# A change to a kernel

A Trainium2 kernel in raw Bass. Each change is traced through the code before it is run; then its result is given, and at the end why.

## The inputs

From the reference program:

~~~python
kernel_name = 'mk_adaln_d1_jaxref_r8_b6ec93'
~~~

The reference program's inputs, by name, type and shape:

~~~text
L0_attn_x: float32 [1, 2048, 128]
L0_attn_Wq: float32 [128, 1024]
L0_attn_bq: float32 [1024]
L0_attn_Wk: float32 [128, 256]
L0_attn_bk: float32 [256]
L0_attn_Wv: float32 [128, 256]
L0_attn_bv: float32 [256]
L0_attn_Wo: float32 [1024, 128]
L0_attn_bo: float32 [128]
L0_ffn_gate: float32 [128, 8]
L0_ffn_experts_w1: float32 [8, 128, 512]
L0_ffn_experts_w2: float32 [8, 512, 128]
L0_ffn_experts_w3: float32 [8, 128, 512]
L0_c: float32 [1, 128]
L0_wmod: float32 [128, 768]
~~~

## The kernel

This version passes the check below. Parts that the changes do not touch are left out, as marked.

~~~python
from contextlib import ExitStack
import numpy as np
import concourse.bass as bass
from concourse import mybir
ALU = mybir.AluOpType
ACT = mybir.ActivationFunctionType
AX = mybir.AxisListType
F32 = mybir.dt.float32
F32R = mybir.dt.float32r
BF16 = mybir.dt.bfloat16
P = 128
BANK = 512
HEAD = 64
HALF = HEAD // 2
LN_EPS = 1e-5
GATE_FLOOR = 0.25
MASKED = -1e30
FAR = 3e38
ROPE_BASE = 10000.0
def rotary_tables(tokens):
    inv_freq = (1.0 / np.float32(ROPE_BASE) ** (np.arange(0, HEAD, 2, dtype=np.float32) / np.float32(HEAD)))
    angle = np.arange(tokens, dtype=np.float32)[:, None] * inv_freq.astype(np.float32)[None, :]
    cos, sin = np.cos(angle).astype(np.float32), np.sin(angle).astype(np.float32)
    return cos, np.concatenate([-sin, sin], 1)
def by_partition(table):
    return np.ascontiguousarray(table.reshape(-1, P, table.shape[1]).transpose(1, 0, 2).reshape(P, -1))
def constants(tokens):
    cos, sin = rotary_tables(tokens)
    row, col = np.arange(P)[:, None], np.arange(P)[None, :]
    return {
        "k_cos": by_partition(cos),
        "k_sin": by_partition(sin),
        "k_ident": np.eye(P, dtype=np.float32),
        "k_causal": np.stack([np.where(col <= row, 0.0, MASKED), np.where(row <= col, 0.0, MASKED)], 1)
        .astype(np.float32),
    }
def block_kernel(nc, x_in, Wq, bq, Wk, bk, Wv, bv, Wo, bo, gate, w1, w2, w3, c, wmod,
                 cos, sin, ident_in, causal_in, out):
    T, E = x_in.shape[1], x_in.shape[2]
    GROUPS = Wk.shape[1] // HEAD
    QH = Wq.shape[1] // HEAD // GROUPS
    PAIRS = QH // 2
    TILES = T // P
    QK = (QH + 1) * HEAD
    QKV = QK + HEAD
    NX, INNER = w1.shape[0], w1.shape[2]
    IT = INNER // P
    SLOT_TILES = 2 * TILES + NX - 1
    SLOT_QUADS, Y_ROWS = 4, 16
    ROW = E + 4
    W_FIRST, W_STEP, FIRST, TOKEN = range(E, ROW)
    Y_SPACE = 3 * T + SLOT_TILES * P
    TB = BANK // P
    SCORE_BANKS, RING_BANKS, KEY_SLOTS = 2, 4, 5
    CHUNKS = TILES // TB
    LEAD = 2 * TB
    EARLY, EARLY_LOWS, LOW_ROWS = TILES - TB, 6, 9
    EARLY_SLOTS = (2 * EARLY * P - NX * (P - 1) + P - 1) // P // TB * TB
    SCALE = float(HEAD) ** -0.5
    assert E == P and SCALE == 0.125 and QH == 4
    PAIR_STEPS = range(CHUNKS * PAIRS)
    N_J = CHUNKS * PAIRS
    LAST = GROUPS * N_J - 1
    def together(J, q, r):
        return q == J % N_J // PAIRS and 2 * (TB - r) <= TB
    def score_step(J, q, r, m):
        return "s", J, q, r, 0 if together(J, q, r) else m
    def weight(x):
        if x[0] in ("s", "max"):
            _, J, m, t, b = x if x[0] == "max" else (x[0], x[1], x[4], x[3], x[2])
            part = 1.0 if b < J % N_J // PAIRS else ((t + 1) if x[0] == "max" else (TB - t)) / TB
            if x[0] == "s" and together(J, b, t):
                part *= 2
            return part * (3.78 if x[0] == "max" else 2.0)
        if x[0] == "gap":
            return x[1]
        return {"pv": 2.1, "qmax": 1.5, "proj": 3.0, "low": 3.0, "qk": 3.5, "poolsum": 0.01, "maxed": 0.25,
                "diagsum": 3.3, "quadsum": 0.01, "sum": 2.8, "rowsum": 12.6, "norm": 2.8, "modulation": 0.01, "norm_x": 0.01, "turn_x": 2.0,
                "out": 8.0, "ln_stats": 1.0, "ln_scale": 1.0, "ln_turn": 2.0, "ln_dev": 0.01, "router": 4.0, "route_exp": 0.01, "count": 4.0, "rowpart": 0.01, "send": 1.0,
                "weights": 1.0}[x[0]]
    def maxima(J, m):
        return [("max", J, m, t, b) for t in range(TB) for b in range(J % N_J // PAIRS + 1)] + [("maxed", J, m)]
    def max_steps(J):
        first, second = maxima(J, 0), maxima(J, 1)
        return first + second[:3] + [("qmax", J, 0)] + second[3:]
    def parts(ch):
        i = ch * TB
        return [("proj", i), ("proj", i + 1), ("low", i), ("proj", i + 2), ("low", i + 1), ("proj", i + 3),
                ("low", i + 2), ("low", i + 3)]
    def turned(ch):
        return [("qk", ch * TB + t) for t in range(TB)]
    def tail_steps(J):
        steps = [("sum", J, m, piece) for m in range(2) for piece in range(3)]
        steps += [("rowsum", J), ("norm", J)]
        return steps + ([("out", J // PAIRS)] if J % PAIRS == PAIRS - 1 else [])
    def diag_steps(J):
        if J // PAIRS == CHUNKS - 1:
            return [("diagsum", J, m, part) for m in range(2) for part in range(2)]
        return [("poolsum", J, m, J // PAIRS) for m in range(2)]
    main = []
    starts, pending = [], []
    for J in PAIR_STEPS:
        starts.append(len(main))
        for q in range(J // PAIRS + 1):
            for r in range(TB):
                main += [("s", J, q, r, 0)] + [("s", J, q, r, 1)] * (not together(J, q, r))
                if q < J // PAIRS and r % 2 == 0:
                    main.append(("gap", 2.1 * len(pending)))
                else:
                    main += pending
                    pending = []
                if r == (1 if q < J // PAIRS else 0) and q > 1:
                    if q < CHUNKS - 1:
                        main += [("poolsum", J, m, q - 1) for m in range(2)]
                    else:
                        main += [("quadsum", J, m, q - 1, part) for m in range(2) for part in range(TB)]
                pending.append(("pv", J, q, r))
    starts.append(len(main))
    before = np.cumsum([0.0] + [weight(x) for x in main])
    begin = [float(before[k]) for k in starts]
    begin += [begin[-1] + x for x in begin[1:3]]
    paired = [k for k in range(1, len(main)) if main[k][0] == main[k - 1][0] == "pv"]
    for k in paired:
        before[k] = before[k - 1]
    def place(items, lo, hi):
        at = [begin[int(x)] + (x % 1) * (begin[int(x) + 1] - begin[int(x)]) for x in (lo, hi)]
        ends = np.cumsum([weight(x) for x in items])
        return [(at[0] + (at[1] - at[0]) * float(end - weight(x) / 2) / float(ends[-1]), x)
                for x, end in zip(items, ends)]
    def merge(*placed):
        return [x for _, x in sorted((y for items in placed for y in items), key=lambda y: y[0])]
    end = N_J
    side = [
        place(turned(2), 2.59, 3.05), place(parts(3), 3.23, 4.08),
# ... lines 135 to 137 left out
        place(diag_steps(6) + tail_steps(6), 7.0, 7.48),
    ] + [place([("qmax", J, 1)], J - 0.03, J - 0.02) for J in range(2, N_J)]\
      + [place(diag_steps(J), J + 1.02, J + 1.1) for J in range(5)]\
      + [place(tail_steps(J), J + 1.36, J + 2.02) for J in range(5)]
# ... lines 142 to 162 left out
    ]
    last_pair = [
        place(diag_steps(5), 6.03, 6.06), place(tail_steps(5), 6.08, 6.36),
        place([("ln_stats", 0)], 6.4, 6.41), place([("ln_dev", 0)], 6.5, 6.51), place([("ln_scale", 0)], 6.52, 6.53),
        place([("ln_turn", r) for r in range(CHUNKS - 1)], 6.62, 6.68),
        place([("router", 0)], 6.72, 6.73), place([("route_exp", 0)], 6.8, 6.81), place([("count", 0)], 6.82, 6.83),
        place([("send", t) for t in range(EARLY)], 6.85, 7.6),
        place([("weights", e) for e in range(EARLY_LOWS)], 7.5, 7.88),
        [(begin[end] + 5e-4, ("weights", e)) for e in range(EARLY_LOWS, NX)],
        [(begin[end] + 1e-3, x) for x in (("rowsum", end - 1), ("norm", end - 1))],
    ]
    ROWPARTS = {("pv", end - 1, 3, 1): (0, 1), ("pv", end - 1, 3, 2): (2, 3, TB, TB + 1, TB + 2), ("pv", end - 1, 3, 3): (TB + 3,)}
    def sums_of_last(order):
        kept = []
        for p, x in order:
            if x[0] in ("poolsum", "quadsum") and x[1] == end - 1:
                continue
            kept.append((p, x))
            if x[0] == "pv" and x[1] == end - 1 and x[2] in (1, 2):
                kept += [(p, ("quadsum", end - 1, m, x[2], x[3])) for m in range(2)]
            kept += [(p, ("rowpart", end - 1, k)) for k in ROWPARTS.get(x, ())]
        return kept
    def group_order(*more):
        return [y for items in ([(float(b), x) for b, x in zip(before, main) if x[0] != "gap"], [(begin[end], x) for x in pending],
                                *side, *more) for y in items]
    def of_group(order, g):
        per_group = {"proj": TILES, "low": TILES, "qk": TILES, "out": CHUNKS}
        alone = ("modulation", "norm_x", "turn_x", "ln_stats", "ln_scale", "ln_dev", "ln_turn", "router", "route_exp", "count", "send",
                 "weights")
        return [x if x[0] in alone else (x[0], x[1] + g * per_group.get(x[0], N_J)) + x[2:] for x in order]
    lead_in = []
    for k in range(TB + 2):
        lead_in += lead[k]
        if k == 1:
            lead_in.append(("modulation", 0))
        if k > 1:
            lead_in += [("max", 0, m, k - 2, 0) for m in range(2)]
    lead_in += [(kind, 0, m) for kind in ("maxed", "qmax") for m in range(2)]
    steps = of_group(lead_in, 0)
    placed = []
    for g in range(GROUPS):
        begun = second_chunk if g else opening
        order = group_order(*begun, *next_group) if g < GROUPS - 1 else sums_of_last(group_order(*begun, *last_pair))
        at = [(p + g * begin[end], x) for (p, _), x in zip(order, of_group([x for _, x in order], g))]
        placed.append(at)
    steps += merge(*placed)
    SCORES, RING, AV = 0, 2, 6
    class Counts:
        def __init__(self, order):
            self.order = order
            self.at = {}
            number = {}
            for x in order:
                self.at[x] = number.setdefault(x[0], 0)
                number[x[0]] += 1
            self.number = number
            self.slot_at, self.engine_of = {}, []
            for x in order:
                for key, engine in {
                    "proj": [(x, "dve")], "qk": [(("q",) + x[1:], "act"), (("k",) + x[1:], "act")],
                    "max": [(x, "dve")], "qmax": [(x, "act")], "rowsum": [(x, "dve")] if x[1] < LAST else [], "rowpart": [(("rowsum", x[1]), "dve")] if x[0] == "rowpart" and x[2] == 0 else [],
                    "out": [(x, "dve")], "turn_x": [(x, "act")], "ln_turn": [(x, "act")], "router": [(x, "dve")], "count": [(x, "dve")],
                }.get(x[0], []):
                    self.slot_at[key] = len(self.engine_of)
                    self.engine_of.append(engine)
            self.vector_links = sum((x[0] == "maxed" and x[1] % N_J >= PAIRS)
                                    + (x[0] == "sum" and x[1] % N_J not in range(PAIRS) and x[3] == 1)
                                    + 2 * (x[0] == "rowsum")
                                    for x in order)
            held = [self.slot_at["rowsum", J] for J in (LAST - 1, LAST)]
            assert held == [len(self.engine_of) - 2, len(self.engine_of) - 1]
            self.lent = [held[0] - SCORE_BANKS + b for b in range(SCORE_BANKS)]
            self.last_scores = self.at["s", LAST, 0, 0, 0]
            assert RING_BANKS == 2 * SCORE_BANKS and self.last_scores % SCORE_BANKS == 0
        def score_bank(self, x):
            k = self.at[x]
            if k < self.last_scores + SCORE_BANKS or (k - self.last_scores) % RING_BANKS < SCORE_BANKS:
                return SCORES + k % SCORE_BANKS
            return RING + self.lent[k % SCORE_BANKS] % RING_BANKS
        def scores_before(self, x):
            k = self.at[x]
            if k < self.last_scores + SCORE_BANKS:
                return k - SCORE_BANKS
            return k - RING_BANKS if k >= self.last_scores + RING_BANKS else None
        def emptied(self, key):
            n = self.slot_at[key]
            return self.engine_of[n], self.engine_of[:n + 1].count(self.engine_of[n])
    def local(J):
        return J % N_J // PAIRS
    QUADS = 7
    quad_of, quad_owner = {}, []
    for x in steps:
        if x[0] == "s" and x[3] == 0:
            _, J, q, _, m = x
            if q < local(J) or q == 0:
                quad_of[J, m, q] = len(quad_owner)
                quad_owner.append((J, m, q))
    def acc_quad(J, m):
        return quad_of[J, m, max(local(J) - 1, 0)] % QUADS
    with ExitStack() as ctx:
        def sb(name, shape, dt=F32):
            return ctx.enter_context(nc.sbuf_tensor(name, shape, dt))
        def sem(name):
            return ctx.enter_context(nc.semaphore(name))
        PS = ctx.enter_context(nc.psum_tensor("PS", [P, 8, BANK], F32))
        ident = sb("ident", [P, P])
        ident16 = sb("ident16", [P, P], BF16)
        causal16 = sb("causal16", [P, 2, P], BF16)
        lower = sb("lower", [P, TILES * (P + HALF + HEAD) + 2 * GROUPS * QKV + 6 * QK])
        lower_at = [0]
        def in_lower(*shape):
            at = lower_at[0]
            lower_at[0] += int(np.prod(shape))
            view = lower[:, at:lower_at[0]]
            return view if len(shape) == 1 else view.rearrange("p (a b) -> p a b", a=shape[0])
        hT = in_lower(TILES, P)
        wqkv, bqkv = in_lower(GROUPS, QKV), in_lower(GROUPS, QKV)
        cos_sb, sin_sb = in_lower(TILES, HALF), in_lower(TILES, HEAD)
        qkv_sb, rotated = in_lower(2, QK), in_lower(2, QK)
        rot_cos, rot_sin = in_lower(QK), in_lower(QK)
        raw = lower[:, 0:NX * 2 * INNER].rearrange("p (x a n) -> p x a n", x=NX, a=2)
        returned = lower[:, 0:2 * TILES * E].rearrange("p (c t e) -> p c t e", c=2, e=E)
        wo_sb = sb("wo_sb", [P, GROUPS, PAIRS, E])
        c_sb = sb("c_sb", [P, 1])
        ones = sb("ones", [P, HEAD])
        gate_sb = sb("gate_sb", [P, NX])
        modcol = sb("modcol", [P, 4])
        gates = sb("gates", [P, 2, E])
        XA = sb("XA", [P, TILES, E])
        stats = sb("stats", [P, TILES, 6])
        moments = sb("moments", [P, TILES, 2])
        rstd = sb("rstd", [P, TILES])
        HALF_W, SLOT_W = PAIRS * BANK, 2 * BANK
        QMAX_W, SPLIT_W = 2 * TB * QH * P, TB * (2 * QK + 1 + P)
        store = sb("store", [P, SPLIT_W + QMAX_W + 6 * HALF_W + KEY_SLOTS * SLOT_W], F32R)
        area, area_at = {}, {}
        at = 0
        for name, words in (("split", SPLIT_W), ("q_max", QMAX_W), ("QT_even", 2 * HALF_W), ("QT_odd", HALF_W),
                            ("QMT", HALF_W), ("KT_free", SLOT_W), ("QT_odd_last", HALF_W), ("QMT_last", HALF_W),
                            ("KT", (KEY_SLOTS - 1) * SLOT_W)):
            area[name], area_at[name] = store[:, at:at + words], at
            at += words
        assert area_at["QT_odd_last"] - area_at["QT_odd"] == 3 * HALF_W and HALF_W == SLOT_W
        two_pairs = {0: area["QT_even"],
                     1: store[:, area_at["QT_odd"]:area_at["QT_odd"] + 6 * HALF_W]}
        def QT_rows(c):
            return two_pairs[c].rearrange("p (j m n) -> p j m n", j=PAIRS, n=BANK)[:, :, 0:2]
        def QT(c, h, lo, hi):
            return QT_rows(c)[:, h // 2, h % 2, lo:hi]
        def QMT(h):
            return area[("QMT", "QMT_last")[h // 2]][:, h % 2 * BANK:(h % 2 + 1) * BANK]
        def QMT_rows(j):
            return area[("QMT", "QMT_last")[j]].rearrange("p (m n) -> p m n", m=2)
        FREE_SLOT = GROUPS * CHUNKS % KEY_SLOTS
        def KT(tile, tiles=1):
            slot = tile // TB % KEY_SLOTS
            others = [s for s in range(KEY_SLOTS) if s != FREE_SLOT]
            of_slot = area["KT_free"] if slot == FREE_SLOT else \
                area["KT"][:, others.index(slot) * SLOT_W:(others.index(slot) + 1) * SLOT_W]
            return of_slot.rearrange("p (a n) -> p a n", a=2)[:, :, tile % TB * P:(tile % TB + tiles) * P]
        q_max = area["q_max"].rearrange("p (c t h n) -> p c t h n", c=2, t=TB, h=QH)
        split = area["split"].rearrange("p (t n) -> p t n", t=TB)
        def halves_of(b):
            return split[:, b, 0:2 * QK].rearrange("p (h a n) -> p h a n", a=2, n=HEAD)
        V = sb("V", [P, TILES + 2 * TB, HEAD])
        def values(i):
            g, t = divmod(i, TILES)
            return t + TILES if t < 2 * TB and g % 2 else t
        part_max = sb("part_max", [P, TB, CHUNKS])
        sum_cols = sb("sum_cols", [P, BANK])
# ... lines 333 to 335 left out
        attnT = sb("attnT", [P, PAIRS, BANK])
        full = sb("full", [P, QUADS, TB, BANK])
        diag = sb("diag", [P, 2, TB, BANK])
        X = full[:, 0].rearrange("p a b -> p (a b)").rearrange("p (i e) -> p i e", e=E)
# ... lines 340 to 346 left out
        BLANK_QUAD = 4
        blank = flat[:, BLANK_QUAD * TB * BANK:BLANK_QUAD * TB * BANK + SLOT_TILES * ROW].rearrange("p (k e) -> p k e", e=ROW)
        EXPERT_W = 4 * INNER
# ... lines 350 to 353 left out
        def in_full(words):
            at = free_at[0]
            free_at[0] += words
            assert free_at[0] <= free_to
            return flat[:, at:at + words]
# ... lines 359 to 371 left out
        FIRST_RAW = beats_at // (2 * INNER)
        NEXT_RAW = rows_early_at // (2 * INNER)
        y_rows = lower[:, 2 * TILES * E:2 * TILES * E + Y_ROWS * E].rearrange("p (k e) -> p k e", e=E)
        def carver(view):
            at = [0]
            def carve(*shape):
                words = int(np.prod(shape))
                part = view[:, at[0]:at[0] + words]
                at[0] += words
                assert at[0] <= view.shape[-1]
                names = "abc"[:len(shape)]
                if len(shape) == 1:
                    return part
                return part.rearrange("p (%s) -> p %s" % (" ".join(names), " ".join(names)),
                                      **{k: v for k, v in zip(names[1:], shape[1:])})
            return carve
        small = carver(wo_sb[:, 0:GROUPS - 1].rearrange("p g j e -> p (g j e)"))
# ... lines 389 to 392 left out
        def tables_of(view):
            small = carver(view)
            over, owner, below = small(NX, 2 * EARLY), small(SLOT_TILES, NX), small(NX, NX)
            picked = owner.rearrange("p k x -> p (k x)")[:, 0:2 * EARLY * NX].rearrange("p (c t x) -> p c t x", c=2, x=NX)
            return (view.rearrange("p (t a b) -> p t a b", a=NX, b=NX), over, owner, below,
                    small(EARLY, NX), small(EARLY, NX), picked)
        TABLES = [tables_of(lower[:, beats_at:hT_early_at]), tables_of(in_full(EARLY * NX * NX))]
# ... lines 400 to 409 left out
        sent = nc.dram_tensor("sent", [SLOT_TILES * P, ROW], F32)
        made = nc.dram_tensor("made", [Y_SPACE, E], F32)
# ... lines 412 to 449 left out
        POOL_OPS = 4
        PROJECTIONS = ((Wq, bq, slice(0, QH * HEAD)), (Wk, bk, slice(QH * HEAD, QK)), (Wv, bv, slice(QK, QKV)))
        ring_sem = {"act": ring_act, "dve": ring_dve}
        n = Counts(steps)
        TURN_BANK, LATE_BANK = AV, AV + 1
        assert LAST % 2 == 1
        BATCH = [(range(EARLY), ((range(LOW_ROWS), rows_low), (range(LOW_ROWS, EARLY), rows_high))),
                 (range(EARLY, TILES), ((range(EARLY, TILES), rows_late),))]
        def row_of(t):
            return [rows[:, t - tiles[0], :] for _, parts in BATCH for tiles, rows in parts if t in tiles][0]
        def quad_turn(k):
            if k == EARLY_SLOTS - 2:
                return EARLY_SLOTS // TB
            q = k // TB + 1
            return q if k % TB == 1 and q < QUADS_OF_SLOTS and q != EARLY_SLOTS // TB else None
        def y_bank(k):
            return LATE_BANK if k > LATE_SEND and k % 2 else 5
        LATE_OUT, LATE_TURN, LATE_ROUTER, LATE_COUNT, LATE_SEND = -1, 1, 2, 5, 7
        QUADS_OF_SLOTS = -(-SLOT_TILES // TB)
        def quad_tiles(n):
            return range(n * TB, min((n + 1) * TB, SLOT_TILES))
        @block.sync
        def _(sp):
            def load_x(tiles, landed):
                sp.dma_start(X[:, tiles], x_in[0].rearrange("(i p) e -> p i e", p=P)[:, tiles]).then_inc(landed, 16)
# ... lines 475 to 495 left out
            def load_raw(e):
                for a, w in enumerate((w1, w3)):
                    sp.dma_start(raw[:, e, a, :], w[e]).then_inc(ld_w13[e], 16)
            for e in range(FIRST_RAW):
# ... lines 500 to 507 left out
            def fetch(k):
                tiles = quad_tiles(k)
                at = k % SLOT_QUADS * TB
                sp.dma_start(slots[:, at:at + len(tiles), :],
                             sent.ap()[tiles[0] * P:(tiles[-1] + 1) * P].rearrange("(k p) e -> p k e", p=P))\
                  .then_inc(fetched[k % SLOT_QUADS], 16)
            sp.wait_ge(ring_filled, n.slot_at["rowsum", LAST - 1] + 1)
            sp.wait_ge(quad_added, n.at["quadsum", LAST, 1, 1, TB - 1] + 1)
            sp.wait_ge(scattered, 2 * (EARLY - LOW_ROWS) * 16)
            fetch(0)
            sp.wait_ge(pv_done, n.number["pv"])
            sp.wait_ge(ring_filled, n.slot_at["rowsum", LAST] + 1)
            sp.wait_ge(diag_added, n.number["diagsum"] // 2)
            sp.dma_start(w2_sb, w2.rearrange("x (t p) e -> p x t e", p=P)).then_inc(ld_w2, 16)
# ... lines 522 to 528 left out
            for k in range(Y_ROWS):
                sp.wait_ge(written[k], len(range(k, SLOT_TILES, Y_ROWS)) * 16)
            for ch in range(CHUNKS):
                for choice in range(2):
# ... lines 533 to 541 left out
        def _(pool):
            chain = [0]
            def link(ins):
                chain[0] += 1
                ins.then_inc(pool_chain, 1)
                return chain[0]
# ... lines 548 to 559 left out
            def walk():
                for x in n.order:
                    if x[0] == "proj":
                        rotary(x)
                    elif x[0] == "send":
                        send(x[1])
                    elif x[0] == "poolsum":
                        _, J, m, q = x
                        ch = local(J)
                        if q > 1:
                            pool.wait_ge(pool_added, n.at["poolsum", J, m, q - 1] + 1)
                        if q < ch:
                            a, b = quad_of[J, m, q] % QUADS, quad_of[J, m, q - 1] % QUADS
                            for r in range(TB):
                                pool.wait_ge(pv_done, n.at["pv", J, q, r] + 1)
                                last = nc.gpsimd.tensor_tensor(full[:, a, r], full[:, a, r], full[:, b, r], ALU.add)
                            last.then_inc(pool_added, 1)
# ... lines 577 to 579 left out
                        if ch:
                            pool.wait_ge(pv_done, n.at["pv", J, ch - 1, TB - 1] + 1)
                            for r in range(TB):
                                last = nc.gpsimd.tensor_tensor(acc[:, r, r * P:BANK], acc[:, r, r * P:BANK],
# ... lines 584 to 613 left out
            def send(t):
                late = t >= EARLY
                pool.wait_ge(slots_ready, 1 + late)
                pool.wait_ge(cleared, 16)
                for choice in range(2):
                    nc.gpsimd.indirect_dma_start(sent.ap(), bass.IndirectOffsetOnAxis(ap=slot_of[:, choice, t:t + 1], axis=0),
                                                 row_of(t), None).then_inc(sent_low if t < LOW_ROWS else scattered, 16)
            walk()
            def split_rows(q):
                width = len(quad_tiles(q)) * P
                pool.wait_ge(x_rounded, q + 1)
                nc.gpsimd.tensor_tensor(h_parts[:, q % 2, 1, 0:width], hT_full[:, q % 2, 0:width],
                                        h_parts[:, q % 2, 0, 0:width].bitcast(F32), ALU.subtract).then_inc(x_split, 1)
            def send_back(k):
                pool.wait_ge(y_copied, k + 1)
                pool.wait_ge(back_ready, k // TB + 1)
                nc.gpsimd.indirect_dma_start(made.ap(), bass.IndirectOffsetOnAxis(ap=back_to[:, k:k + 1], axis=0),
                                             y_rows[:, k % Y_ROWS, :], None).then_inc(written[k % Y_ROWS], 16)
            split_rows(0)
            for k in range(SLOT_TILES):
                if k >= 2:
                    send_back(k - 2)
                if k == LATE_SEND:
                    for t in range(EARLY, TILES):
                        send(t)
                if quad_turn(k) is not None:
                    split_rows(quad_turn(k))
            send_back(SLOT_TILES - 2)
            send_back(SLOT_TILES - 1)
        @block.scalar
        def _(act):
# ... lines 645 to 656 left out
            def deviation_of_x(batch):
                t = slice(batch * LEAD, (batch + 1) * LEAD)
                act.wait_ge(var_ready, 1 + batch)
                nc.scalar.activation(rstd[:, t], moments[:, t, 1], ACT.Sqrt).then_inc(std_ready, 1)
            deviation_of_x(0)
            act.wait_ge(modcol_ready, 1)
            def modulated(to, bank, k):
                return nc.scalar.activation(to.rearrange("p a b -> p (a b)"), PS[:, bank, :], ACT.Identity,
                                            bias=modcol[:, 2 * k:2 * k + 1], scale=modcol[:, 2 * k + 1:2 * k + 2])
            def modulated_x(r):
                act.wait_ge(norm_transposed, r + 1)
                modulated(hT[:, r * TB:(r + 1) * TB, :], r, 0).then_inc(hT_ready, 1)
# ... lines 669 to 671 left out
            def deviation(batch):
                tiles = BATCH[batch][0]
                act.wait_ge(var_ready, 3 + batch)
                nc.scalar.activation(rstd[:, tiles[0]:tiles[-1] + 1], moments[:, tiles[0]:tiles[-1] + 1, 1], ACT.Sqrt)\
                  .then_inc(std_ready, 1)
            def exp_of_logits(batch):
                n_tiles = len(BATCH[batch][0])
                act.wait_ge(logits_ready, 1 + batch)
                nc.scalar.activation(tok_w[:, 0:n_tiles], logits[:, 0:n_tiles], ACT.Exp).then_inc(exp_logits, 1)
            def weights_rounded(e):
                act.wait_ge(ld_w13[e], 32)
                if e == 0:
                    act.wait_ge(ring_filled, n.slot_at["qmax", LAST, 1] + 1)
                if (e + 1) * EXPERT_W > area_at["QT_odd"]:
                    J = LAST if e >= EARLY_LOWS else LAST - 1
                    act.wait_ge(scores_ready, max(n.at[x] for x in n.order if x[:2] == ("s", J)) + 1)
                nc.scalar.copy(parts_of[:, e, :, 0, :], raw[:, e]).then_inc(w_rounded, 1)
            def ring_to(dst, key, width, shape=()):
                slot = n.slot_at[key]
                act.wait_ge(ring_filled, slot + 1)
                src = PS[:, RING + slot % RING_BANKS, 0:width]
                if len(shape) == 1:
                    src = src.rearrange("p (a b) -> p a b", a=shape[0])
                elif shape:
                    src = src.rearrange("p (a b n) -> p a b n", a=shape[0], b=shape[1])
                nc.scalar.activation(dst, src, ACT.Copy).then_inc(ring_act, 1)
            def exps(x):
                _, J, q, r, m = x
                ch = local(J)
                bank = n.score_bank(x)
                if q < ch:
                    k = quad_of[J, m, q]
                    if r == 0 and k >= QUADS:
                        oJ, om, oq = quad_owner[k - QUADS]
                        if oq >= local(oJ) - 1:
                            act.wait_ge(ring_filled, n.slot_at["rowsum", oJ] + 1)
                        else:
                            if ("poolsum", oJ, om, oq + 1) in n.at:
                                act.wait_ge(pool_added, n.at["poolsum", oJ, om, oq + 1] + 1)
                            else:
                                act.wait_ge(quad_added, n.at["quadsum", oJ, om, oq + 1, TB - 1] + 1)
                    if r == 0 and k == BLANK_QUAD:
                        act.wait_ge(cleared, 16)
                    act.wait_ge(scores_ready, n.at[x] + 1)
                    nc.scalar.activation(full[:, k % QUADS, r, :], PS[:, bank, :], ACT.Exp).then_inc(probs_ready, 1)
                else:
                    if r == 0 and J > 0:
                        act.wait_ge(pv_done, n.at["pv", J - 1, local(J - 1), TB - 1] + 1)
                        if ("poolsum", J - 1, m, local(J - 1)) in n.at:
                            act.wait_ge(pool_added, n.at["poolsum", J - 1, m, local(J - 1)] + 1)
                        else:
                            act.wait_ge(diag_added, n.at["diagsum", J - 1, m, 1] // 2 + 1)
                    act.wait_ge(scores_ready, n.at[x] + 1)
                    if together(J, q, r):
                        w = BANK - r * P
                        nc.scalar.activation(diag[:, :, r, r * P:BANK],
# ... lines 728 to 732 left out
            def round_parts(x):
                b, ch = x[1] % TB, x[1] // TB
                act.wait_ge(rotated_ready, n.at[x] + 1)
                if ("k", x[1] - TB) in n.slot_at:
                    act.wait_ge(ring_filled, n.slot_at["k", x[1] - TB] + 1)
                q = rotated[:, b % 2, 0:QH * HEAD].rearrange("p (h n) -> p h n", n=HEAD)
                k = rotated[:, b % 2, QH * HEAD:QK].unsqueeze(1).broadcast_to([P, 2, HEAD])
                nc.scalar.copy(halves_of(b)[:, :, 0, :], rotated[:, b % 2].rearrange("p (h n) -> p h n", n=HEAD))
                nc.scalar.copy(split[:, b, 2 * QK + 1:2 * QK + 1 + P].rearrange("p (a n) -> p a n", a=2), k).then_inc(parts_ready, 1)
                nc.scalar.copy(q_max[:, ch % 2, b, :, 0:HEAD], q).then_inc(q_max_ready, 1)
            def walk():
                for x in n.order:
                    if x[0] == "low":
                        round_parts(x)
# ... lines 747 to 770 left out
            def turned_rows(q):
                width = len(quad_tiles(q)) * P
                act.wait_ge(x_turned, q + 1)
                if q >= 2:
                    act.wait_ge(x_split, q - 1)
                    act.wait_ge(gu_filled, (q - 1) * TB)
                nc.scalar.activation(hT_full[:, q % 2, 0:width], PS[:, TURN_BANK, 0:width], ACT.Identity,
                                     bias=modcol[:, 2:3], scale=modcol[:, 3:4]).then_inc(x_scaled, 1)
                nc.scalar.activation(h_parts[:, q % 2, 0, 0:width], PS[:, TURN_BANK, 0:width], ACT.Identity,
                                     bias=modcol[:, 2:3], scale=modcol[:, 3:4]).then_inc(x_rounded, 1)
            turned_rows(0)
            def hidden_out(k):
                act.wait_ge(hidden_turned, k + 1)
                if k >= 2:
                    act.wait_ge(y_filled, k - 1)
                nc.scalar.copy(hidden_T[:, k % 2].rearrange("p t n -> p (t n)"), PS[:, 4, :]).then_inc(hidden_copied, 1)
            deviation(1)
            for k in range(SLOT_TILES):
# ... lines 789 to 797 left out
                if k == LATE_ROUTER + 1:
                    exp_of_logits(1)
                if quad_turn(k) is not None:
                    turned_rows(quad_turn(k))
            hidden_out(SLOT_TILES - 1)
        @block.vector
        def _(dve):
            chain = [0]
            def link(ins):
                chain[0] += 1
                ins.then_inc(dve_chain, 1)
                dve.wait_ge(dve_chain, chain[0])
            def tile_stats(source, tiles):
                for i in tiles:
                    last = nc.vector.bn_stats(stats[:, i, :], source[:, i, :])
                link(last)
                for i in tiles:
                    last = nc.vector.bn_aggr(moments[:, i, :], stats[:, i, :])
                link(last)
            def variance(tiles):
                t = slice(tiles[0], tiles[-1] + 1)
                nc.vector.tensor_scalar(moments[:, t, 1], moments[:, t, 1], LN_EPS, None, ALU.add)\
                  .then_inc(var_ready, 1)
            def normalise(source, to, tiles, part):
                t = slice(tiles[0], tiles[-1] + 1)
                dve.wait_ge(std_ready, part)
                link(nc.vector.reciprocal(rstd[:, t], rstd[:, t]))
                for i in tiles:
                    last = nc.vector.tensor_scalar(to(i)[:, 0:E], source[:, i, :], moments[:, i, 0:1],
                                                   rstd[:, i:i + 1], ALU.subtract, ALU.mult)
                    if i % TB == TB - 1:
                        last.then_inc(norm_ready, 1)
# ... lines 830 to 854 left out
            def scale_queries(groups):
                for t in (wqkv, bqkv):
                    q_cols = t[:, groups, 0:QH * HEAD]
                    last = nc.vector.tensor_scalar(q_cols, q_cols, SCALE, None, ALU.mult)
                last.then_inc(q_scaled, 1)
# ... lines 860 to 879 left out
            def vlink(ins):
                vlinks[0] += 1
                ins.then_inc(vector_chain, 1)
                dve.wait_ge(vector_chain, vlinks[0])
            def step(x):
                def ring_wait(key):
                    dve.wait_ge(ring_filled, n.slot_at[key] + 1)
                    return RING + n.slot_at[key] % RING_BANKS
                kind = x[0]
                if kind == "norm_x":
# ... lines 890 to 892 left out
                elif kind == "ln_stats":
                    dve.wait_ge(ring_dve, n.emptied(("out", GROUPS * CHUNKS - 2))[1])
                    tile_stats(XA, range(EARLY))
                    variance(range(EARLY))
                    dve.wait_ge(pv_done, n.at["pv", LAST - N_J, CHUNKS - 1, TB - 1] + 1)
                    dve.wait_ge(ring_filled, n.slot_at["k", GROUPS * TILES - 1] + 1)
                    tables()
# ... lines 900 to 925 left out
                elif kind == "max":
                    _, J, m, t, b = x
                    ch = J % N_J // PAIRS
                    bank = ring_wait(x)
                    width = BANK if b < ch else (t + 1) * P
                    if b < ch:
                        nc.vector.reduce_max(part_max[:, t, b:b + 1], PS[:, bank, 0:width], AX.X).then_inc(ring_dve, 1)
                    else:
                        head = 2 * (J % PAIRS) + m
                        nc.vector.tensor_tensor_reduce(
                            out=PS[:, bank, 0:width], in0=PS[:, bank, 0:width], in1=later_keys[:, BANK - width:BANK],
                            scale=1.0 if ch else -1.0, scalar=-FAR if ch else FAR, op0=ALU.add,
                            op1=ALU.max if ch else ALU.min,
                            accum_out=part_max[:, t, b:b + 1] if ch else q_max[:, 0, t, head, HEAD:HEAD + 1]).then_inc(ring_dve, 1)
                elif kind == "maxed":
                    _, J, m = x
                    ch = J % N_J // PAIRS
                    dve.wait_ge(ring_dve, n.emptied(("max", J, m, TB - 1, ch))[1])
                    if ch:
# ... lines 945 to 947 left out
                elif kind == "quadsum":
                    _, J, m, q, k = x
                    dve.wait_ge(pv_done, n.at["pv", J, q, k] + 1)
                    if q > 1:
                        if ("poolsum", J, m, q - 1) in n.at:
                            dve.wait_ge(pool_added, n.at["poolsum", J, m, q - 1] + 1)
                        else:
                            dve.wait_ge(quad_added, n.at["quadsum", J, m, q - 1, k] + 1)
                    a, b = quad_of[J, m, q] % QUADS, quad_of[J, m, q - 1] % QUADS
                    nc.vector.tensor_tensor(full[:, a, k], full[:, a, k], full[:, b, k], ALU.add).then_inc(quad_added, 1)
                elif kind == "diagsum":
                    _, J, m, part = x
                    ch = local(J)
                    acc = full[:, acc_quad(J, m)]
                    if part == 0:
# ... lines 963 to 969 left out
                elif kind == "sum":
                    _, J, m, piece = x
                    ch = local(J)
                    acc = full[:, acc_quad(J, m)]
                    if piece == 0:
# ... lines 975 to 988 left out
                elif kind == "rowsum":
                    J = x[1]
# ... lines 991 to 996 left out
                elif kind == "norm":
                    J = x[1]
                    dve.wait_ge(pv_done, n.at["pv", J, local(J), TB - 1] + 1)
                    nc.vector.tensor_tensor(attnT[:, J % PAIRS, :], PS[:, AV + J % 2, :], inv_rows[:], ALU.mult)\
                      .then_inc(attn_ready, 1)
# ... lines 1002 to 1008 left out
            def weights_low(e):
                dve.wait_ge(w_rounded, e + 1)
                nc.vector.tensor_tensor(parts_of[:, e, :, 1, :], raw[:, e], parts_of[:, e, :, 0, :].bitcast(F32),
                                        ALU.subtract).then_inc(low_dve, 1)
            def tables():
                dve.wait_ge(numbered, 1)
                link(nc.vector.tensor_copy(numbers, expert_of[:]))
                nc.vector.tensor_tensor(upto, numbers[:, 0:NX].unsqueeze(1).broadcast_to([P, NX, NX]),
                                        numbers[:, 0:NX].unsqueeze(2).broadcast_to([P, NX, NX]), ALU.is_le)
                nc.vector.scalar_tensor_tensor(out=earlier16, in0=causal16[:, 1, :], scalar=0.0, in1=ident16[:],
                                               op0=ALU.is_ge, op1=ALU.subtract)
                nc.vector.tensor_scalar(ones16, causal16[:, 0, :], 0.0, 1.0, ALU.mult, ALU.add).then_inc(masks16_ready, 1)
            def per_expert(t, n_tiles):
                return t.unsqueeze(1).broadcast_to([P, n_tiles, NX])
            def ranks(batch, logits_ps, taken):
                nt = len(BATCH[batch][0])
                lg, bt = logits[:, 0:nt], TABLES[batch][0][:, 0:nt]
                nc.vector.tensor_copy(lg, logits_ps.rearrange("p (t x) -> p t x", x=NX)).then_inc(taken, 1)
# ... lines 1027 to 1040 left out
            def weights(batch):
                tiles, row_parts = BATCH[batch]
                nt, picked = len(tiles), TABLES[batch][6]
                rk, tw, ts, sec = rank[:, 0:nt], tok_w[:, 0:nt], tok_sum[:, 0:nt], second[:, 0:nt]
                for part, rows in row_parts:
# ... lines 1046 to 1064 left out
            def place_rows(batch, counts):
                tiles = BATCH[batch][0]
                nt = len(tiles)
                c3 = counts.rearrange("p (t x) -> p t x", x=NX)
                bd, pl, rk, picked = TABLES[batch][4][:, 0:nt], TABLES[batch][5][:, 0:nt], rank[:, 0:nt], TABLES[batch][6]
# ... lines 1070 to 1079 left out
            def up_to(batch, t, to):
                below = TABLES[batch][3]
                link(nc.vector.tensor_tensor(below, upto, t.unsqueeze(1).broadcast_to([P, NX, NX]), ALU.mult))
                link(nc.vector.reduce_sum(to, below, AX.X))
            def owners(batch, tiles, bounds, to):
                m = len(tiles)
                of = TABLES[batch][2][:, 0:m]
                k = numbers[:, tiles[0]:tiles[-1] + 1]
                link(nc.vector.tensor_tensor(of, bounds.unsqueeze(1).broadcast_to([P, m, NX]),
                                             k.unsqueeze(2).broadcast_to([P, m, NX]), ALU.is_le))
                link(nc.vector.reduce_sum(to, of, AX.X))
            def early_places(bank):
# ... lines 1092 to 1107 left out
                dve.sem_inc(ring_dve, 1)
                owners(0, range(EARLY_SLOTS), until, owner_of[:, 0:EARLY_SLOTS])
                nc.vector.tensor_copy(expert_of[:, 0:EARLY_SLOTS], owner_of[:, 0:EARLY_SLOTS]).then_inc(owners_ready, 1)
            def late_tables(bank):
# ... lines 1112 to 1126 left out
            def late_owners():
# ... lines 1128 to 1131 left out
                nc.vector.tensor_scalar(until_late, until_late, total, float(NX), ALU.add, ALU.add)
                owners(1, tiles, until, to)
                owners(1, tiles, until_late, after_all)
                link(nc.vector.tensor_scalar(after_all, after_all, float(NX - 1), None, ALU.min))
# ... lines 1136 to 1148 left out
            def addresses(q):
                dve.wait_ge(fetched[q % SLOT_QUADS], (q // SLOT_QUADS + 1) * 16)
                tiles = slice(quad_tiles(q)[0], quad_tiles(q)[-1] + 1)
                at = q % SLOT_QUADS * TB
                tail = [slots[:, at:at + len(quad_tiles(q)), k] for k in (W_FIRST, W_STEP, FIRST, TOKEN)]
                link(nc.vector.tensor_tensor(other[:, tiles], tail[2], owner_of[:, tiles], ALU.not_equal))
                link(nc.vector.tensor_tensor(weight_of[:, tiles], other[:, tiles], tail[1], ALU.mult))
                link(nc.vector.tensor_tensor(weight_of[:, tiles], weight_of[:, tiles], tail[0], ALU.add))
                nc.vector.scalar_tensor_tensor(out=back_to[:, tiles], in0=other[:, tiles], scalar=float(T), in1=tail[3],
                                               op0=ALU.mult, op1=ALU.add).then_inc(back_ready, 1)
            def y_out(k):
                dve.wait_ge(y_filled, k + 1)
                if k >= Y_ROWS:
                    dve.wait_ge(written[k % Y_ROWS], k // Y_ROWS * 16)
                nc.vector.scalar_tensor_tensor(out=y_rows[:, k % Y_ROWS, :], in0=PS[:, y_bank(k), 0:E],
                                               scalar=weight_of[:, k:k + 1], in1=gates[:, 1, :],
                                               op0=ALU.mult, op1=ALU.mult).then_inc(y_copied, 1)
# ... lines 1166 to 1202 left out
            def of_chunk(t, ch):
                return t[:, ch * TB:(ch + 1) * TB].rearrange("p a b -> p (a b)")
# ... lines 1205 to 1210 left out
        def _(pe):
# ... lines 1212 to 1218 left out
            def turn_x(r, bank):
                pe.wait_ge(norm_ready, r + 1)
                for t in range(TB):
                    last = nc.tensor.transpose(PS[:, bank, t * P:(t + 1) * P], normed[:, r * TB + t, :], ident[:])
                return last
# ... lines 1224 to 1231 left out
            def need(s, value):
                if known.get(id(s), 0) < value:
                    known[id(s)] = value
                    pe.wait_ge(s, value)
            def step(x):
                def ring_bank(key):
                    k = n.slot_at[key]
                    if k >= RING_BANKS:
                        engine = n.engine_of[k - RING_BANKS]
                        need(ring_sem[engine], n.engine_of[:k - RING_BANKS + 1].count(engine))
                    return RING + k % RING_BANKS
                def taken(key):
                    if key in n.slot_at:
                        engine, count = n.emptied(key)
                        need(ring_sem[engine], count)
# ... lines 1247 to 1355 left out
                elif kind == "rowsum":
                    J = x[1]
# ... lines 1358 to 1391 left out
            def count(bank, nt):
                marks = mask16[:, 0:nt].rearrange("p t x -> p (t x)")
                nc.tensor.matmul(bank[:, nt * NX:2 * nt * NX], ones16, marks, start=True, stop=True)
                last = nc.tensor.matmul(bank[:, 0:nt * NX], earlier16, marks, start=True, stop=False)
                for t in range(nt - 1):
                    last = nc.tensor.matmul(bank[:, (t + 1) * NX:nt * NX], ones16,
                                            mask16[:, t:t + 1, :].broadcast_to([P, nt - 1 - t, NX]),
                                            start=False, stop=(t == nt - 2))
                return last
            pe.wait_ge(pads_ready, 1)
            def turn_rows(q):
                pe.wait_ge(fetched[q % SLOT_QUADS], (q // SLOT_QUADS + 1) * 16)
                if q >= 1:
                    pe.wait_ge(x_rounded, q)
                for j, k in enumerate(quad_tiles(q)):
                    last = nc.tensor.transpose(PS[:, TURN_BANK, j * P:(j + 1) * P], slots[:, q % SLOT_QUADS * TB + j, 0:E], ident[:])
                last.then_inc(x_turned, 1)
# ... lines 1409 to 1422 left out
            def turn_hidden(k):
                pe.wait_ge(hidden_ready, k + 1)
                if k >= 1:
                    pe.wait_ge(hidden_copied, k)
                for t in range(IT):
                    last = nc.tensor.transpose(PS[:, 4, t * P:(t + 1) * P], hidden[:, k % 2, t * P:(t + 1) * P], ident[:])
                last.then_inc(hidden_turned, 1)
# ... lines 1430 to 1443 left out
            def late(k):
                bank = PS[:, LATE_BANK]
                if k == LATE_OUT:
                    pe.wait_ge(attn_ready, n.at["norm", LAST] + 1)
                    for t in range(TB):
                        for j in range(PAIRS):
# ... lines 1450 to 1466 left out
            for x in n.order:
                if x == ("norm", LAST):
                    pe.wait_ge(attn_ready, n.at["norm", LAST - 1] + 1)
                    turn_rows(0)
                step(x)
# ... lines 1472 to 1491 left out
_INS = ["L0_attn_x", "L0_attn_Wq", "L0_attn_bq", "L0_attn_Wk", "L0_attn_bk", "L0_attn_Wv", "L0_attn_bv",
        "L0_attn_Wo", "L0_attn_bo", "L0_ffn_gate", "L0_ffn_experts_w1", "L0_ffn_experts_w2",
        "L0_ffn_experts_w3", "L0_c", "L0_wmod"]
_OUTS = [((1, 2048, 128), "float32")]
def kernel(**inputs):
# ... lines 1497 to 1504 left out
    for name, a in laid.items():
        arrays[f"in_{name}_dram"] = a
        args.append(nc.dram_tensor(f"in_{name}_dram", a.shape, _mybir.dt.from_np(a.dtype), kind="ExternalInput").ap())
    for i, (shape, dtype) in enumerate(_OUTS):
        dt = _mybir.dt.from_np(_np.dtype(dtype))
        args.append(nc.dram_tensor(f"out_{i}_dram", shape, dt, kind="ExternalOutput").ap())
# ... lines 1511 to 1514 left out
~~~

## The check

Each version is built for the chip and then run in the instruction-level simulator with its race detector on. The run must end, and the outputs must be finite and agree with the reference within bounds. A version can fail by a data race, a semaphore race, a deadlock, NaN or inf, wrong values, a read of memory that it has not written, or a refusal by the build. The simulator fills memory that was never written with NaN and refuses most reads of bytes that still belong to an earlier tile.

## Change 1, to the kernel above

~~~diff
--- before.py
+++ after.py
@@ -205,7 +205,38 @@
         order = group_order(*begun, *next_group) if g < GROUPS - 1 else sums_of_last(group_order(*begun, *last_pair))
         at = [(p + g * begin[end], x) for (p, _), x in zip(order, of_group([x for _, x in order], g))]
         placed.append(at)
-    steps += merge(*placed)
+    def local(J):
+        return J % N_J // PAIRS
+    QUADS = 7
+    def quads_in(order):
+        owners = []
+        for x in order:
+            if x[0] == "s" and x[3] == 0:
+                _, J, q, _, m = x
+                if q < local(J) or q == 0:
+                    owners += [(J, k, q) for k in range(2)] if together(J, q, 0) else [(J, m, q)]
+        return owners
+    def sums_behind_values(placed):
+        at = {x: p for items in placed for p, x in items}
+        ends = sorted({p for x, p in at.items() if x[0] == "pv"})
+        owners = quads_in([x for x in merge(*placed)])
+        wanted = {}
+        for old, (J, m, q) in zip(owners, owners[QUADS:]):
+            if old[2] >= local(old[0]) - 1 and q < local(J):
+                p = at["s", J, q, 0, m]
+                wanted[old[0]] = min(p, wanted.get(old[0], p))
+        shift = {}
+        for x, p in at.items():
+            if x[0] == "rowsum" and x[1] < LAST:
+                behind = min(e for e in ends if e >= p)
+                if x[1] % N_J not in (6,) and behind < wanted.get(x[1], behind + 1):
+                    shift[x[1]] = behind + 1e-6 - p
+        return [[(p + shift.get(x[1], 0.0) if x[0] in ("rowsum", "norm") else
+                  p + shift.get(x[1] * PAIRS + PAIRS - 1, 0.0) if x[0] == "out" else p, x) for p, x in items]
+                for items in placed]
+    steps += merge(*sums_behind_values(placed))
+    quad_owner = quads_in(steps)
+    quad_of = {key: k for k, key in enumerate(quad_owner)}
     SCORES, RING, AV = 0, 2, 6
     class Counts:
         def __init__(self, order):
@@ -247,16 +278,6 @@
         def emptied(self, key):
             n = self.slot_at[key]
             return self.engine_of[n], self.engine_of[:n + 1].count(self.engine_of[n])
-    def local(J):
-        return J % N_J // PAIRS
-    QUADS = 7
-    quad_of, quad_owner = {}, []
-    for x in steps:
-        if x[0] == "s" and x[3] == 0:
-            _, J, q, _, m = x
-            if q < local(J) or q == 0:
-                quad_of[J, m, q] = len(quad_owner)
-                quad_owner.append((J, m, q))
     def acc_quad(J, m):
         return quad_of[J, m, max(local(J) - 1, 0)] % QUADS
     with ExitStack() as ctx:
~~~

### Trace

1. The hunks in order.
 - Hunk 1 replaces `steps += merge(*placed)`. It moves `local` and `QUADS` up and adds `quads_in` and `sums_behind_values`. The latter moves "rowsum", "norm" and "out" to later positions. It touches the order that all engines walk, and so the ring banks 2 to 5, `ring_filled`, `ring_dve`, `attn_ready`, the AV banks and `full`.
 - Hunk 1 also builds `quad_owner` and `quad_of` from `quads_in(steps)`.
 - Hunk 2 deletes the old definitions of `local`, `QUADS`, `quad_of` and `quad_owner`.

2. Constants. `_OUTS` gives T = 2048 and E = 128, so TILES = 16, TB = 4 and CHUNKS = 4. QH = 4 gives PAIRS = 2 and N_J = 8. LAST = 8·GROUPS − 1.

3. Does the quad numbering change? The new branch needs `together(J, q, 0)`, that is `2 * (TB - r) <= TB` with r = 0, or 8 <= 4. That is false, so every owner is still `(J, m, q)` in score order. All names exist before use: `together` is defined above, and `acc_quad` runs later. Nothing changes here.
 Per group the quads are: J = 0 to 3, two each (0..7); J = 4: 8..11; J = 5: 12..15; J = 6: 16..21; J = 7: 22..27. That makes 28 = 4·7, so the slots align from group to group.

4. Which tails can move? `wanted[J]` is the first score that reuses a quad with `old[2] >= local(old[0]) - 1`. For J = 5 (local 2), the q = 1 quads are 14 and 15. Their successors are 21 = (6, 1, 2) and 22 = (7, 0, 0). Both have q < local = 3, so `wanted[5]` is the position of `("s", 6, 2, 0, 1)`. Only residue 6 and LAST are excluded, so J = 5 of the last group qualifies.

5. Positions inside J = 6. For q < 3, scores weigh 2.0 each. At even r, `main.append(("gap", 2.1 * len(pending)))` runs; at odd r the pending "pv" steps are emitted.
 - Entering J = 6 one pv is pending, the last of J = 5.
 - r = 0: 4 + 2.1. r = 1: 4, then two pvs of 2.1 each. One pair of trips takes 14.3.
 - The paired pv takes its predecessor's position through `before[k] = before[k - 1]`. The pv pairs lie at 10.1, 24.4, 38.7, 53.0 and so on, relative to `begin[6]`.
 - q = 3: scores 4 + 3 + 2 + 1 and pvs 4·2.1 give 18.4.
 - The whole of J = 6 is 6·14.3 + 18.4 = 104.2, and about 104.3 with the ten 0.01 sums (two poolsums, eight quadsums).
 - q = 2 starts at 57.2, so its m = 1 score is at about 59.2, which is `wanted[5]`.

6. The tail of J = 5 in the last group: `place(tail_steps(5), 6.08, 6.36)`. The weights are six sums of 2.8 (16.8), rowsum 12.6, norm 2.8, and out 8.0 because 5 % 2 == 1. The total is 40.2.
 - rowsum centre: 23.1/40.2 = 0.5746, so 6.2409, or 25.1 units.
 - norm centre: 30.8/40.2 = 0.766, so 6.2945, or 30.7 units.
 - out centre: 36.2/40.2 = 0.9005, so 6.3321, or 34.6 units.

7. The shift. `behind = min(e for e in ends if e >= p)` with p = 25.1 misses the pair at 24.4 and takes 38.7. 38.7 < 59.2, so the shift is about 13.6. The new positions are rowsum 38.7, norm about 44.3 and out about 48.2. The "out" index is `GROUPS * CHUNKS - 2` in the last group, and `x[1] * PAIRS + PAIRS - 1` = LAST − 2, the same J, so "out" does move with it.

8. What sits between the old and new place of "out"? `place([("ln_stats", 0)], 6.4, 6.41)` has its centre at 6.405, or 42.2 units. "ln_stats" is in neither shifted kind, so it stays. Before the change, out at 34.6 precedes ln_stats at 42.2. After it, ln_stats at 42.2 precedes both norm (44.3) and out (48.2). The margins are about 2 and 6 units, far above the rounding and the 0.01 weights.

9. Does the order matter on the Vector engine? The ln_stats step starts with `dve.wait_ge(ring_dve, n.emptied(("out", GROUPS * CHUNKS - 2))[1])`. `emptied` returns the count of "dve" ring slots up to and including that slot, and `"out": [(x, "dve")]` makes the out slot one of them.
 - The count therefore includes the release by the Vector engine of exactly this out slot.
 - The Vector engine's own walk takes ln_stats before norm and out. Its stream is in order, so the wait stops everything behind it. Architecture, in the Trainium skill, says that each engine has its own instruction stream and program counter.
 - Could another increment make up the number? The printed ring_dve increments (`max`, and the sem_inc in `early_places`) are Vector instructions, one per dve slot in slot order. The releasing lines of "out" are in a part left out (1002-1008), but the dve tag and `emptied` define them as this engine's. Dve slots with a later number come behind in the same queue, since slot numbers follow `order`.
 - Even if the tensor engine ran ahead, it needs `attn_ready` from norm of this J, which also sits behind ln_stats. ring_dve therefore stays below the count, and the wait is never met.

10. Do the remaining places fail sooner?
 - The assert `held == [len - 2, len - 1]`: rowsum LAST − 1 is excluded from shifts, rowsum LAST stays at its first rowpart, and the moved out at 6.46 is still ahead of both, so the assert holds.
 - The wait in `exps` on `ring_filled` of the old rowsum: the shift is taken only for `behind < wanted`, so the rowsum still precedes the reusing score in the order.
 - Ring slot numbers, `n.at` and the waits are recomputed from the same `steps` for all engines, so slots and counts move together.
 - AV bank and `attnT` reuse after later norms depends on tensor steps in left-out lines; no guess is made.

11. Weighing. The quad numbering and the name moves are harmless. The moved tail of J = 5 in the last group puts "out" after "ln_stats", whose first wait needs that very "out" to have been emptied by the same engine. The order is fixed when the kernel is built, so the stall occurs on every schedule. The build has no printed reason to refuse it, and the run stops with the Vector engine waiting on `ring_dve` and the others behind it. The forecast is a deadlock.

Verdict before the run: it deadlocks (chance of passing: 4 in 100).

### Result

The version deadlocked.

~~~text
DeadlockException: Deadlock detected!
simulate(): machine quiescent with 28 timeline(s) still parked — deadlock:
  core 0 I-12519: parked on SemWait { wait: SyncWait { sync_type: semaphore, id: 135, ant_name: Some("attn_ready"), wait_mode: sem_ge_imm, wait_value: Some(30), wait_reg: None }, receive_overhead_ns: 12 }
  core 0 I-1289: parked on SemWait { wait: SyncWait { sync_type: semaphore, id: 132, ant_name: Some("pv_done"), wait_mode: sem_ge_imm, wait_value: Some(294), wait_reg: None }, receive_overhead_ns: 35 }
  core 0 I-3635: parked on SemWait { wait: SyncWait { sync_type: semaphore, id: 130, ant_name: Some("scores_ready"), wait_mode: sem_ge_imm, wait_value: Some(531), wait_reg: None }, receive_overhead_ns: 8 }
[cut]
~~~

## Trying a fix

Steps 7 to 9 found it. `attn_ready` at 30 is the wait for the norm of J = 29, which is LAST − 2 if GROUPS is 4, held behind "ln_stats". The `pv_done` and `scores_ready` waits likely follow; the cut hides the rest. Only this tail needs exclusion.

~~~diff
--- before.py
+++ after.py
@@ -228,5 +228,5 @@
         shift = {}
         for x, p in at.items():
-            if x[0] == "rowsum" and x[1] < LAST:
+            if x[0] == "rowsum" and x[1] < LAST - 2:
                 behind = min(e for e in ends if e >= p)
                 if x[1] % N_J not in (6,) and behind < wanted.get(x[1], behind + 1):
~~~

The tail of LAST − 2 returns to 25.1, 30.7 and 34.6 units, so its "out" precedes "ln_stats" at 42.2 again. LAST − 1 was already excluded by residue 6, and all other shifts stay. Earlier groups apparently ran to this point with their shifts, and the end of the last group has its old order. A hidden race or a left-out reuse remains the main risk, and it is small. Chance of passing: 91 in 100.

The patched version passed the check.

The run confirms that the build and the check pass with the tail of LAST − 2 left in place; the patched version was not run on a chip. The patch cures the fault and gives up only the shift of that tail's "rowsum", "norm" and "out". The printed `last_pair` list offers another place: "ln_stats" and the steps that need it could be placed after the moved "out", which no run tested.

## Why change 1 failed

The deciding rule is that a stream cannot get past a wait that only its own later instruction can satisfy. The Trainium skill (Architecture) gives each engine its own instruction stream and program counter, so a chip would hang as well; not run. Before the change, the placement alone protected these lines: the last group's "out" stood ahead of "ln_stats", and nothing moved it.

The trace in hindsight. The forecast was right. Step 8 decided it, by placing "ln_stats" between the old and the new "out"; step 9 turned that into a self-wait. Step 9 rested partly on the left-out releasing lines of "out", and took from the dve tag and `emptied` that the Vector engine releases that slot. The printed messages show the wait on `attn_ready`; the Vector engine's wait on `ring_dve` is not among the printed lines and is read from the code. Step 10 left AV bank and `attnT` reuse open; the patched version, which still shifts tails of the earlier groups and early ones of the last group, shows no fault there under the check.

To carry over. When a change moves steps in an order that several engines walk, list the steps that stay put between the old and new places, and check whether any of them waits, directly or through another engine, on a count that the moved step produces. Such a wait is never met when the work that could meet it stands behind it in the same stream.
